# A change to a kernel

A Trainium2 kernel in raw Bass. Each change is traced through the code before it is run; then its result is given, and at the end why.

## The inputs

The reference program's inputs, by name, type and shape:

~~~text
L0_attn_x: float32 [8, 512, 128]
L0_attn_Wq: float32 [128, 128]
L0_attn_bq: float32 [128]
L0_attn_Wk: float32 [128, 128]
L0_attn_bk: float32 [128]
L0_attn_Wv: float32 [128, 128]
L0_attn_bv: float32 [128]
L0_attn_Wo: float32 [128, 128]
L0_attn_bo: float32 [128]
L0_ffn_W1: float32 [8, 128, 512]
L0_ffn_b1: float32 [8, 512]
L0_ffn_W2: float32 [8, 512, 128]
L0_ffn_b2: float32 [8, 128]
L0_ffn_Wr: float32 [128, 8]
L0_ffn_br: float32 [8]
L1_attn_Wq: float32 [128, 128]
L1_attn_Wk: float32 [128, 128]
L1_attn_Wv: float32 [128, 128]
L1_attn_Wo: float32 [128, 128]
L1_ffn_router_w: float32 [16, 128]
L1_ffn_router_b: float32 [16]
L1_ffn_w1: float32 [16, 128, 512]
L1_ffn_b1: float32 [16, 512]
L1_ffn_w2: float32 [16, 512, 128]
L1_ffn_b2: float32 [16, 128]
~~~

## The kernel

This version passes the check below. Parts that the changes do not touch are left out, as marked.

~~~python
from contextlib import ExitStack
import concourse.bass as bass
import numpy as np
from concourse import mybir
ALU = mybir.AluOpType
ACT = mybir.ActivationFunctionType
F32 = mybir.dt.float32
BF16 = mybir.dt.bfloat16
I32 = mybir.dt.int32
U32 = mybir.dt.uint32
AX_X = mybir.AxisListType.X
P = 128
D = 128
BATCHES, SEQ = 8, 512
TOKENS = BATCHES * SEQ
NT = TOKENS // P
GT = SEQ // P
NG = NT // GT
HEADS = 16
HD = D // HEADS
DFF = 512
FC = DFF // P
LN_EPS = 1e-5
CAPACITY = -(-5 * TOKENS * 2 // (4 * 16))
E0, S0 = 8, 2
# ... lines 26 to 30 left out
REGION = TOKENS + S0 * P
SPARE = MOE[0]["tiles"] * S0 * P - PAIRS
ROW = D + 1
TAG = 65536.0
NEG = -3.0e38
WROW = FC * P + FC * D + FC + D
FFN0, ATTN, FFN1, LINATTN = range(4)
SUBLAYERS = [FFN0, ATTN, FFN0, FFN1, LINATTN, FFN1]
PARTS = 3
# ... lines 40 to 43 left out
HALF = 64
GROUPS = NG * 4
QK_RING = 4
HI_RING = 3
AHEAD = 2
XCHUNKS = 4
RING = 4
PAIR = 2
def constant_layout():
    at, out = 0, {}
    for name, n in [("ident", P), ("before", P), ("ones", P), ("tokid", NT), ("eoff", E1),
                    ("region", E1), ("jtab", 16), ("tile", MOE[0]["tiles"]),
# ... lines 56 to 92 left out
    at, out = 0, {}
# ... lines 94 to 97 left out
def build(nc, x_in, cst_in, w_in, ex0_in, ex1_in, out):
# ... lines 99 to 102 left out
    with ctx:
        def sb(name, shape, dt=F32):
            return ctx.enter_context(nc.sbuf_tensor(name, shape, dt))
        def sem(name):
            return ctx.enter_context(nc.semaphore(name))
        X = sb("X", [P, NT, D])
        CST = sb("CST", [P, CN])
        WT = sb("WT", [P, WN])
        BST = sb("BST", [P, NT, 6])
        LN = sb("LN", [P, 12, NT])
        MEAN, RSTD = LN[:, 0, :], LN[:, 1, :]
        YC = sb("YC", [P, 2, 2, GT, D])
        GATE = sb("GATE", [P, 2, NT])
        XS = sb("XS", [P, 2, GT, D])
        XT = sb("XT", [P, 2, SEQ])
        PS = ctx.enter_context(nc.psum_tensor("PS", [P, 8 * 512], F32))
        def bank(n, a=0, b=512):
            return PS[:, 512 * n + a:512 * n + b]
        def cst(name):
            a, n = CL[name]
            return CST[:, a:a + n]
        def wt(name):
            a, n = WL[name]
            return WT[:, a:a + n]
        ident = cst("ident")
        ARENA = 157 * 256 + 128
        arena = sb("arena", [P, ARENA])
        class Carver:
            def __init__(self):
                self.at = 0
            def __call__(self, shape, dt=F32, rows=P):
# ... lines 134 to 138 left out
                self.at += n
                if dt != F32:
                    v = v.bitcast(dt)
                names = "abcde"[:len(shape)]
                if len(shape) > 1:
                    v = v.rearrange(f"p ({' '.join(names)}) -> p {' '.join(names)}",
# ... lines 145 to 151 stand in the diff
        PL = cv([2, GT, E1])
        MB = cv([2, GT, E1], BF16)
        SUM = cv([2, E1], BF16)
        SUMF = cv([E1])
        R1 = cv([20, NT])
        SLOT = cv([2, NT], U32)
        RE = cv([8, E0])
        ETF = cv([MOE[0]["tiles"]])
        ET = cv([MOE[0]["tiles"]], I32)
        TT = cv([MOE[0]["tiles"], E0])
        TW = cv([MOE[0]["tiles"], E0])
        TSF = cv([2, MOE[0]["tiles"]])
# ... lines 164 to 169 stand in the diff
        HT = cv([PAIR, FC, S1 * P])
        YS = cv([RING, S1, D])
# ... lines 172 to 177 stand in the diff
        KH = cv([HI_RING, 2, SEQ], BF16)
        at_weights = cv.at
        PT = cv([2, 4, GT, SEQ])
        at_main = cv.at
        VA = cv([NT, HEADS, HD + 1])
# ... lines 183 to 186 left out
        OT = cv([SEQ])
        RD = cv([GT, 4])
        AO = cv([GT, D])
        AT = cv([SEQ])
        cv.at = at_weights
# ... lines 192 to 196 left out
        cv = Carver()
# ... lines 198 to 202 left out
        LKF = cv([2, GT, D])
        LV = cv([2, GT, D + 1])
# ... lines 205 to 207 left out
        LAO = cv([2, GT, D])
        LAT = cv([2, SEQ])
        ZERO = sb("ZERO", [P, S0, ROW])
        ones_bf = sb("ones_bf", [P, P], BF16)
        before_bf = sb("before_bf", [P, P], BF16)
        BUFS = [nc.dram_tensor("dispatched0", (E0 * REGION + SPARE, ROW), F32).ap(),
                nc.dram_tensor("dispatched1", (E1 * REGION, ROW), F32).ap()]
        YK = nc.dram_tensor("expert_out", (PAIRS + SLOTS, D), F32).ap()
        QKD = nc.dram_tensor("qk_parts", (BATCHES, 2, PARTS, P, SEQ), BF16).ap()
        s_x = [sem(f"x_loaded{c}") for c in range(XCHUNKS)]
        s_cst, s_wt = sem("cst_loaded"), sem("weights_loaded")
        s_zero, s_cleared = sem("zeros_made"), sem("scratch_cleared")
        s_dve, s_pool_chain = sem("dve_step"), sem("pool_step")
# ... lines 221 to 226 stand in the diff
        s_mask, s_rank = sem("chosen_ready"), sem("ranks_done")
        s_counts, s_tiles, s_tails = sem("counts_done"), sem("tiles_ready"), sem("tails_cleared")
        s_slot, s_disp = sem("slots_ready"), sem("rows_dispatched")
# ... lines 230 to 247 left out
        s_nmf, s_nmp, s_nmt = sem("negmax_ready"), sem("negmax_transposed"), sem("negmax_copied")
        s_av, s_ot = sem("av_done"), sem("av_copied")
        s_tp, s_td = sem("av_transposed"), sem("av_normalised")
        s_ap, s_at, s_op, s_od = sem("ao_transposed"), sem("at_copied"), sem("wo_done"), sem("residual_done")
# ... lines 252 to 257 left out
        def ffn_of(L):
            return sum(k in (FFN0, FFN1) for k in SUBLAYERS[:L])
# ... lines 260 to 269 left out
        def scattered0(f, r):
            return sum(rounds(j, r) * moe_of(j)["S"] * 16 for j in range(f))
        def chunks_held(S):
            return 4 if S * P <= 512 else 2
        def hidden_chunk(S, q):
            n = chunks_held(S)
            at = 2048 // n * (q % n)
# ... lines 277 to 284 stand in the diff
            def __call__(self, ins):
                ins.then_inc(self.s, 1)
                self.n += 1
                self.eng.wait_ge(self.s, self.n)
            def many(self, *all_ins):
                for ins in all_ins:
                    ins.then_inc(self.s, 1)
                self.n += len(all_ins)
                self.eng.wait_ge(self.s, self.n)
        @block.sync
        def _(sp):
            xs, n = x_in.rearrange("(t p) d -> p t d", p=P), NT // XCHUNKS
            for c in range(XCHUNKS):
                if c == 1:
                    sp.dma_start(CST[:, :], cst_in).then_inc(s_cst, 16)
                    sp.dma_start(WT[:, :], w_in).then_inc(s_wt, 16)
                sp.dma_start(X[:, n * c:n * c + n, :], xs[:, n * c:n * c + n, :]).then_inc(s_x[c], 16)
            sp.wait_ge(s_zero, 1)
# ... lines 303 to 308 left out
            def fetch(L, i, u):
                f = ffn_of(L)
                src = YK[0:PAIRS, :].rearrange("(k t p) c -> p k t c", k=2, p=P)
                if not (isinstance(i, int) and i == 0):
                    sp.wait_ge(s_comb, i * 2 + (f * NG + u - 1))
# ... lines 314 to 320 left out
            def moe(L):
# ... lines 322 to 325 left out
                S, tiles, ex = m["S"], m["tiles"], ex_in[SUBLAYERS[L] == FFN1]
                buf = BUFS[0 if S == S0 else 1]
                if S == S0:
                    sp.wait_ge(s_tiles, first_kind(f) + 1)
                    for e in range(E0):
                        end = sp.value_load(CNT[0:1, e:e + 1], min_val=e * REGION, max_val=e * REGION + TOKENS)
                        sp.dma_start(buf[bass.ds(end, S0 * P), :].rearrange("(p r) c -> p r c", p=P),
                                     ZERO[:, :, :]).then_inc(s_tails, 16)
                    sp.wait_ge(s_tails, 16 * E0 * (first_kind(f) + 1))
                sp.wait_ge(s_disp, 16 * 2 * NT * (f + 1))
                if f == 0:
                    sp.wait_ge(s_cleared, CLEARED)
                def load(i, c):
                    tau, r = i * RING + c, c % RING
                    if S == S0:
                        row = sp.value_load(TS[0:1, bass.ds(tau, 1)], min_val=0, max_val=E0 * REGION + SPARE - S0 * P)
                        e = sp.value_load(ET[0:1, bass.ds(tau, 1)], min_val=0, max_val=E0 - 1)
                    else:
                        row, e = tau * REGION, tau
                    if not (isinstance(i, int) and i == 0 and c < RING):
                        sp.wait_ge(s_yc, T0 + tau - (RING - 1))
# ... lines 347 to 422 left out
            def deliver(i, u):
                t0 = i * (2 * GT) + u * GT
                sp.wait_ge(s_comb, i * 2 + (NG * ffn_of(L) + u + 1))
                sp.dma_start(res[:, bass.ds(t0, GT), :], X[:, bass.ds(t0, GT), :]).then_inc(s_out, 16)
# ... lines 427 to 431 left out
            deliver(NG // 2 - 1, 1)
            sp.wait_ge(s_out, 16 * NG)
# ... lines 434 to 439 stand in the diff
                S, tiles = m["S"], m["tiles"]
# ... lines 441 to 447 stand in the diff
                    for k in range(2):
                        pool.indirect_dma_start(buf, bass.IndirectOffsetOnAxis(ap=SLOT[:, k, t:t + 1], axis=0),
                                                XR[:, k, t, :], None).then_inc(s_disp, 16)
# ... lines 451 to 463 left out
            def attention(L):
                pool.wait_ge(s_comb, NG * (ffn_of(L) - 1) + 1)
# ... lines 466 to 468 left out
                for i in range(0, NG // 2):
                    for u in range(2):
                        pool.wait_ge(s_rope, i * 8 + (4 * u + 4))
                        pool.tensor_tensor(QF[:, u], QF[:, u], QT[:, :, :], ALU.add).then_inc(s_rot, 1)
                        pool.wait_ge(s_hi, i * 2 + u + 1)
# ... lines 474 to 479 stand in the diff
                elif kind == ATTN:
                    attention(L)
# ... lines 482 to 488 stand in the diff
                    act.wait_ge(s_var, i * 2 + (dev0(L) + u + 1))
                    cols = bass.ds(i * (2 * GT) + u * GT, GT)
# ... lines 491 to 497 stand in the diff
                S, tiles = m["S"], m["tiles"]
                func = ACT.Gelu_apprx_tanh if SUBLAYERS[L] == FFN0 else ACT.Gelu
# ... lines 500 to 502 left out
                def rows(i, u, more=True):
                    transposed_group(L, i, u)
                    act.activation(XR[:, :, bass.ds(i * 2 * GT + u * GT, GT), 0:D],
                                   XS[:, u].unsqueeze(1).to_broadcast((P, 2, GT, D)), ACT.Copy)\
# ... lines 507 to 517 stand in the diff
                    tau, r = i * RING + c, c % RING
                    for q in range(FC):
                        act.wait_ge(s_h, tau * FC + (T0 * FC + q + 1))
# ... lines 521 to 532 left out
            def attention(L):
# ... lines 534 to 537 left out
                def split(i, u):
# ... lines 539 to 541 left out
                    act.activation(QP[:, u, 0], QF[:, u], ACT.Copy).then_inc(s_hi, 1)
                    act.wait_ge(s_r1, i * 2 + (u + 1))
                    act.activation(QP[:, u, 1], QR[:, u], ACT.Copy).then_inc(s_mid, 1)
                def step(i):
                    ahead(i, 1)
                    split(i, 0)
                    ahead(i + 1, 0)
                    split(i, 1)
# ... lines 550 to 556 left out
                def exp(G, j, k):
                    act.wait_ge(s_e, 16 * G + 4 * j + k + 1)
                    if k == 0 and j == 0 and G >= 2:
                        act.wait_ge(s_av, G - 1)
# ... lines 561 to 570 stand in the diff
                    if j == 1 and 0 <= G + 1 < GROUPS:
                        act.wait_ge(s_nmp, G + 2)
                        if G >= 0:
                            act.wait_ge(s_nmi[G % QK_RING], 32 * (G // QK_RING + 1))
                        act.activation(NMT[0:32, :], bank(7, 0, P)[0:32, :], ACT.Copy).then_inc(s_nmt, 1)
                    if j == 3 and 0 <= G - 1 < GROUPS:
                        act.wait_ge(s_av, G)
                        if G > 1:
                            act.wait_ge(s_tp, G - 1)
                        act.activation(OT[:, :], bank(6), ACT.Copy).then_inc(s_ot, 1)
# ... lines 581 to 587 stand in the diff
                deviation(L)
                def front(i, u):
                    n = i * 2 + (u + 1)
# ... lines 591 to 595 left out
                    act.activation(LV[:, u, :, 0:D],
                                   PS[:, 1024:2048].rearrange("p (a b) -> p a b", a=GT)[:, :, D:2 * D],
                                   ACT.Copy).then_inc(s_lv, 1)
# ... lines 599 to 601 left out
                def back(i, u):
                    n = i * 2 + (u + 1)
                    act.wait_ge(s_la, n)
                    act.activation(LAT[:, u], bank(7), ACT.Copy).then_inc(s_lat, 1)
# ... lines 606 to 629 left out
        def _(pe):
            pe.wait_ge(s_cst, 16)
            pe.wait_ge(s_wt, 16)
            def transpose_group(L, i, u):
                pe.wait_ge(s_xs, i * 2 + (NG * L + u + 1))
                for j in range(GT):
                    mm = pe.transpose(bank(u, P * j, P * j + P), XS[:, u, j, :], ident)
                mm.then_inc(s_tr, 1)
            def moe(L):
                f = ffn_of(L)
                m, T0 = moe_of(f), TILES0[ffn_of(L)]
                E, S, tiles = m["E"], m["S"], m["tiles"]
                wr = wt("r0" if SUBLAYERS[L] == FFN0 else "r1")
                N = S * P
                def logits(i, u):
                    pe.wait_ge(s_xt, i * 2 + (NG * L + u + 1))
                    if not (isinstance(i, int) and i == 0):
                        pe.wait_ge(s_lgc, i * 2 + (NG * f + u - 1))
                    for j in range(GT):
                        mm = pe.matmul(bank(2 + u, E * j, E * j + E), XT[:, u, P * j:P * j + P], wr,
                                       start=True, stop=True)
                    mm.then_inc(s_lg, 1)
                def ranks(i, u):
                    pe.wait_ge(s_mask, i * 2 + (NG * f + u + 1))
                    m_ = MB[:, u].rearrange("p a b -> p (a b)")[:, 0:GT * E]
# ... lines 655 to 659 left out
                    pe.matmul(bank(4 + u, 0, GT * E).rearrange("p (a b) -> p a b", b=E), ones_bf[:, :],
                              SUM[:, u, 0:E].unsqueeze(1).to_broadcast((P, GT, E)), start=False, stop=True)\
                      .then_inc(s_rank, 1)
                def step(i, u):
                    ranks(i, u)
                    if not (isinstance(i, int) and i == NG // 2 - 1 and u == 1):
# ... lines 666 to 681 stand in the diff
                    pe.wait_ge(s_tiles, first_kind(f) + 1)
                pe.wait_ge(s_slot, NG * (f + 1))
                def turn(i, c):
# ... lines 685 to 688 left out
                    for s in range(S):
                        mm = pe.transpose(bank(4, P * s, P * s + P), XP[:, r, s, 0:D], ident)
                    mm.then_inc(s_xpt, 1)
                def hidden(i, c):
# ... lines 693 to 695 left out
                    for q in range(FC):
                        if not (isinstance(i, int) and i == 0 and c == 0 and q < chunks_held(S)):
                            pe.wait_ge(s_g, tau * FC + (T0 * FC + q + 1 - chunks_held(S)))
                        for a in range(0, N, 512):
                            b = min(N, a + 512)
                            mm = pe.matmul(hidden_chunk(S, q)[:, a:b],
# ... lines 702 to 731 left out
            def attention(L):
# ... lines 733 to 745 left out
                def step(i):
                    front(i, 0)
                    transpose_group(L, i, 1)
                    front(i, 1)
                    transpose_group(L, i + 1, 0)
# ... lines 751 to 772 left out
                def weigh(G, k):
# ... lines 774 to 777 left out
                    for j in range(4):
                        mm = pe.matmul(bank(6)[32 * j:32 * j + HD + 1, :], VA[:, G // 4 * GT + k, G % 4 * 4 + j, :],
                                       PT[:, G % 2, j, k, :], start=(k == 0), stop=(k == GT - 1))
                    if k == GT - 1:
                        mm.then_inc(s_av, 1)
# ... lines 783 to 786 left out
                def turn_values(G):
                    pe.wait_ge(s_ot, G + 1)
                    for a in range(GT):
                        mm = pe.transpose(bank(7, P * a, P * a + P), OT[:, P * a:P * a + P], ident)
                    mm.then_inc(s_tp, 1)
                def turn_out(b):
                    pe.wait_ge(s_td, 4 * b + 4)
                    for a in range(GT):
                        mm = pe.transpose(bank(7, P * a, P * a + P), AO[:, a, :], ident)
                    mm.then_inc(s_ap, 1)
                def project(b):
                    pe.wait_ge(s_at, b + 1)
                    for a in range(GT):
# ... lines 800 to 808 stand in the diff
                        scores(G, j, 0)
                        scores(G, j, 1)
                    if has_w:
                        weigh(G - 1, j)
                    if has_e:
                        scores(G, j, 2)
                        scores(G, j, 3)
                    if has_m:
                        H = G + AHEAD
                        if j == 0:
                            pe.wait_ge(s_st[H % QK_RING], LOADS * (H // QK_RING + 1))
                            pe.wait_ge(s_hi_in[H % HI_RING], HI_LOADS * (H // HI_RING + 1))
# ... lines 821 to 850 stand in the diff
                    transpose_group(L, i, u)
                def f2(i, u):
                    n = i * 2 + (u + 1)
                    pe.wait_ge(s_xt, n + NG * L)
                    pe.matmul(bank(4), wt("lq"), XT[:, u, :], start=True, stop=True).then_inc(s_lq, 1)
                def f3(i, u):
# ... lines 857 to 860 left out
                    for j in range(GT):
                        mm = pe.matmul(KVb[:, j, :], XT[:, u, P * j:P * j + P], wt("lkv"), start=True, stop=True)
                    mm.then_inc(s_lk, 1)
                def b1(i, u):
# ... lines 865 to 868 left out
                    for j in range(GT):
                        mm = pe.matmul(bank(4, 0, D + 1), LKF[:, u, j, :], LV[:, u, j, :],
# ... lines 871 to 928 left out
        def _(dve):
            chain = Chain(dve, s_dve)
            def group_stats(t0):
                for j in range(GT):
                    ins = dve.bn_stats(BST[:, bass.ds(t0 + j, 1), :].rearrange("p a b -> p (a b)"),
                                       X[:, bass.ds(t0 + j, 1), :].rearrange("p a b -> p (a b)"))
                return ins
            def variance(L, cols, steps):
                me, m2e, mo, m2o = [BST[:, cols, k] for k in (1, 2, 4, 5)]
# ... lines 938 to 945 left out
                dve.tensor_scalar(a[6], a[8], 1.0 / D, LN_EPS, ALU.mult, ALU.add).then_inc(s_var, 1)
            def scaling(L, cols, n, steps):
                a = [LN[:, k, cols] for k in range(12)]
                dve.wait_ge(s_sd, n + (dev0(L) + 1))
                steps(dve.reciprocal(a[9], a[7]))
                steps(dve.tensor_tensor(a[10], a[9], a[9], ALU.mult))
                steps(dve.tensor_tensor(a[11], a[10], a[6], ALU.mult))
# ... lines 953 to 959 stand in the diff
                f = ffn_of(L)
                dve.wait_ge(s_yin[u], i * 32 + 32 * (NG // 2 * f + 1))
                t0 = i * (2 * GT) + GT * u
                for k in range(2):
                    for j in range(GT):
                        xt = X[:, bass.ds(t0 + j, 1), :].rearrange("p a b -> p (a b)")
                        ins = dve.scalar_tensor_tensor(
# ... lines 967 to 970 left out
                    else:
                        ins.then_inc(s_comb, 1)
            def arrive(L, i, u, steps):
                if fused(L):
                    t0 = i * (2 * GT) + GT * u
                    if L:
                        combine(L - 1, i, u, steps)
                        dve.wait_ge(s_comb, i * 2 + (NG * ffn_of(L - 1) + u + 1))
                    steps(group_stats(t0))
                    variance(L, bass.ds(t0, GT), steps)
            def scale(L, i, u, steps):
                if fused(L):
                    scaling(L, bass.ds(i * (2 * GT) + GT * u, GT), i * 2 + u, steps)
            def front_steps(L):
                return (7 if L == 0 else 8) + 5 if fused(L) else 0
            def normalise(L, i, u, *waits):
                for s, n in waits:
                    dve.wait_ge(s, n)
                for j in range(GT):
                    t = i * (2 * GT) + (GT * u + j)
                    ins = dve.tensor_scalar(XS[:, u, j, :], X[:, bass.ds(t, 1), :].rearrange("p a b -> p (a b)"),
                                            MEAN[:, bass.ds(t, 1)], RSTD[:, bass.ds(t, 1)],
                                            ALU.subtract, ALU.mult)
                ins.then_inc(s_xs, 1)
            def moe(L):
                f = ffn_of(L)
                m, T0 = moe_of(f), TILES0[ffn_of(L)]
# ... lines 998 to 1007 stand in the diff
                    else:
                        n = i * 2 + (u - 1)
                        normalise(L, i, u, (s_tr, n + NG * L), (s_row, n + NG * f))
                lg = LG[:, :, 0:E]
                w = [RT[k][:, :, 0:E] for k in range(3)]
                oh = [OH[:, k, :, 0:E] for k in range(2)]
# ... lines 1014 to 1016 left out
                def choose(i, u, steps):
                    t0 = i * (2 * GT) + GT * u
                    def best(k, scores):
                        m_, i_ = r[k][:, bass.ds(t0, GT)], r[2 + k][:, bass.ds(t0, GT)]
                        steps(dve.tensor_reduce(m_, scores, AX_X, ALU.max))
                        steps(dve.tensor_tensor(w[0], scores, m_.unsqueeze(2).to_broadcast((P, GT, E)), ALU.is_equal))
                        steps(dve.tensor_tensor(w[1], w[0], every("eoff"), ALU.mult))
                        steps(dve.tensor_reduce(i_, w[1], AX_X, ALU.min))
                        steps(dve.tensor_tensor(oh[k], every("eoff"), i_.unsqueeze(2).to_broadcast((P, GT, E)),
                                                ALU.is_equal))
                    n = i * 2 + (NG * f + u + 1)
                    dve.wait_ge(s_lg, n)
                    dve.tensor_tensor(lg, bank(2 + u, 0, GT * E).rearrange("p (a b) -> p a b", a=GT), rb, ALU.add)\
                       .then_inc(s_lgc, 1)
                    dve.wait_ge(s_lgc, n)
                    best(0, lg)
                    steps(dve.scalar_tensor_tensor(out=w[2], in0=oh[0], scalar=NEG, in1=lg,
                                                   op0=ALU.mult, op1=ALU.add))
                    best(1, w[2])
                    m_ = MB[:, u].rearrange("p a b -> p (a b)")[:, 0:GT * E].rearrange("p (a b) -> p a b", a=GT)
                    dve.tensor_tensor(m_, oh[0], oh[1], ALU.add).then_inc(s_mask, 1)
                    dve.wait_ge(s_mask, n)
                    steps(dve.tensor_reduce(SUMF[:, 0:E], m_.rearrange("p a b -> p b a"), AX_X, ALU.add))
                    steps(dve.tensor_tensor(SUM[:, 1 - u, 0:E], SUM[:, u, 0:E], SUMF[:, 0:E], ALU.add))
                def place(i, u, steps):
                    t0 = i * (2 * GT) + GT * u
                    dve.wait_ge(s_rank, i * 2 + (NG * f + u + 1))
                    steps(dve.tensor_tensor(w[0], bank(4 + u, 0, GT * E).rearrange("p (a b) -> p a b", a=GT),
                                            every("region"), ALU.add))
                    steps(dve.tensor_tensor(PL[:, :, :, 0:E], OH[:, :, :, 0:E],
# ... lines 1047 to 1076 stand in the diff
                                            cst("jtab").unsqueeze(1).to_broadcast((P, E, 16)), ALU.is_gt))
                    dve.tensor_tensor(CNT[:, :], n_e, cst("region")[:, 0:E], ALU.add).then_inc(s_dve, 1)
                    chain.n += 1
                    chain(dve.tensor_reduce(RE[:, 0, :], JT[:, :, :], AX_X, ALU.add))
                    chain(dve.tensor_tensor_scan(RE[:, 1, :], cst("ones")[:, 0:E], RE[:, 0, :], 0.0,
# ... lines 1082 to 1091 left out
                    dve.tensor_tensor(TS[:, :], TSF[:, 0, :], cst("tilerow"), ALU.add).then_inc(s_tiles, 1)
                dve.tensor_tensor(r[4], r[1], r[0], ALU.subtract).then_inc(s_gap, 1)
# ... lines 1094 to 1158 left out
            def attention(L):
                rc, rs = cst("rope_c"), cst("rope_s")
                def norm(i, u):
                    if isinstance(i, int) and i == 0:
                        normalise(L, i, u)
                    else:
                        normalise(L, i, u, (s_tr, i * 2 + (NG * L + u - 1)))
# ... lines 1166 to 1183 left out
                def step(i, u, i2, u2):
                    arrive(L, i2, u2, chain)
                    rope(i, u)
                    scale(L, i2, u2, chain)
                    norm(i2, u2)
# ... lines 1189 to 1209 left out
                def negmax(G):
# ... lines 1211 to 1216 left out
                    dve.scalar_tensor_tensor(out=NMF[:, 1, :], in0=mx, scalar=-1.0, in1=NMB[:, :],
                                             op0=ALU.mult, op1=ALU.subtract).then_inc(s_nmf, 1)
                def normalised(G):
# ... lines 1220 to 1223 left out
                    if gg == 0 and G >= 4:
                        dve.wait_ge(s_ap, G // 4)
                    dve.tensor_tensor(AO.rearrange("p a (h d) -> p a h d", h=HEADS)[:, :, 4 * gg:4 * gg + 4, :],
                                      sums[:, :, :, 0:HD],
                                      RD.unsqueeze(3).to_broadcast((P, GT, 4, HD)), ALU.mult)\
                       .then_inc(s_td, 1)
                def residual(b):
                    dve.wait_ge(s_op, b + 1)
                    xb = X[:, b * GT:b * GT + GT, :]
                    dve.tensor_tensor(xb, bank(7).rearrange("p (a b) -> p a b", a=GT), xb, ALU.add)\
# ... lines 1234 to 1247 stand in the diff
                            maxima(G + AHEAD, j, 1)
                        if j == 3 and G + AHEAD < GROUPS:
                            negmax(G + AHEAD)
                dve.wait_ge(s_od, NG)
# ... lines 1252 to 1323 left out
            dve.tensor_copy(before_bf[:, :], cst("before"))
            chain(dve.tensor_copy(ones_bf[:, :], cst("ones")))
# ... lines 1326 to 1383 left out
~~~

## The check

Each version is built for the chip and then run in the instruction-level simulator with its race detector on. The run must end, and the outputs must be finite and agree with the reference within bounds. A version can fail by a data race, a semaphore race, a deadlock, NaN or inf, wrong values, a read of memory that it has not written, or a refusal by the build. The simulator fills memory that was never written with NaN and refuses most reads of bytes that still belong to an earlier tile.

## Change 1, to the kernel above

~~~diff
--- before.py
+++ after.py
@@ -145,7 +145,6 @@
                                     **{k: s for k, s in zip(names[:-1], shape[:-1])})
                 return v
         cv = Carver()
-        XR = cv([2, NT, ROW])
         LG = cv([GT, E1])
         RT = [cv([GT, E1]) for _ in range(3)]
         OH = cv([2, GT, E1])
@@ -164,6 +163,10 @@
         TS = cv([MOE[0]["tiles"]], I32)
         CNT = cv([E0], I32)
         JT = cv([E0, 16])
+        XRB = cv([2, 2, GT, ROW])
+        RKB = cv([2, GT * E0])
+        shared = cv.at
+        XR = cv([2, NT, ROW])
         WE = cv([RING, WROW])
         XP = cv([RING, S1, ROW])
         XPT = cv([PAIR, S1 * P])
@@ -172,6 +175,7 @@
         IDF = cv([RING, 3, S1])
         ID = cv([RING, S1], U32)
         cv = Carver()
+        cv.at = shared
         QS = cv([QK_RING, 4, SEQ], BF16)
         KS = cv([QK_RING, 4, SEQ], BF16)
         QH = cv([HI_RING, 2, SEQ], BF16)
@@ -221,6 +225,7 @@
         s_var, s_sd = sem("variance_ready"), sem("deviation_ready")
         s_xs, s_tr, s_xt = sem("xs_ready"), sem("xs_transposed"), sem("xt_ready")
         s_row = sem("rows_copied")
+        s_stats, s_rk = sem("batch_stats_ready"), sem("ranks_copied")
         s_lg, s_lgc = sem("logits_done"), sem("logits_copied")
         s_gap, s_ex = sem("score_gap_ready"), sem("gap_exp_ready")
         s_sum = sem("choices_summed")
@@ -277,8 +282,10 @@
             return PS[:, at:at + S * P]
         def fused(L):
             return L == 0 or SUBLAYERS[L - 1] in (FFN0, FFN1) and SUBLAYERS[L] in FUSED
+        def hidden_route(L):
+            return L > 0 and SUBLAYERS[L - 1] == ATTN
         def dev0(L):
-            return sum(NG if fused(j) else 1 for j in range(L))
+            return sum(0 if hidden_route(j) else NG if fused(j) else 1 for j in range(L))
         class Chain:
             def __init__(self, eng, s):
                 self.eng, self.s, self.n = eng, s, 0
@@ -434,6 +441,7 @@
         @block.gpsimd
         def _(pool):
             nc.gpsimd.memset(ZERO[:, :, :], 0.0).then_inc(s_zero, 1)
+            chain = Chain(pool, s_pool_chain)
             def moe(L):
                 f = ffn_of(L)
                 m, T0 = moe_of(f), TILES0[ffn_of(L)]
@@ -441,7 +449,7 @@
                 buf = BUFS[0 if S == S0 else 1]
                 if S == S1:
                     pool.wait_ge(s_cleared, CLEARED)
-                for t in range(NT):
+                for t in range(0 if hidden_route(L) else NT):
                     if t % GT == 0:
                         pool.wait_ge(s_row, NG * f + t // GT + 1)
                         pool.wait_ge(s_slot, NG * f + t // GT + 1)
@@ -474,6 +482,69 @@
                         pool.tensor_tensor(QR[:, u], QF[:, u], QP[:, u, 0], ALU.subtract).then_inc(s_r1, 1)
                         pool.wait_ge(s_mid, i * 2 + u + 1)
                         pool.tensor_tensor(QP[:, u, 2], QR[:, u], QP[:, u, 1], ALU.subtract).then_inc(s_lo, 1)
+                chain(pool.memset(SUM[:, 0], 0.0))
+                for r in range(NG):
+                    route(L + 1, r)
+            def route(L, r):
+                f, u, t0, E = ffn_of(L), r % 2, r * GT, E0
+                cols = slice(t0, t0 + GT)
+                me, m2e, mo, m2o = [BST[:, cols, k] for k in (1, 2, 4, 5)]
+                a = [LN[:, k, cols] for k in range(12)]
+                R = [R1[:, k, cols] for k in range(20)]
+                rows = XRB[:, u]
+                w = RKB[:, u, :].rearrange("p (a b) -> p a b", a=GT)
+                half = PL[:, 0, :, 0:E]
+                n = NG * f + r + 1
+                pool.wait_ge(s_stats, r + 1)
+                chain.many(pool.tensor_tensor(a[2], me, mo, ALU.add),
+                           pool.tensor_tensor(a[3], me, mo, ALU.subtract),
+                           pool.tensor_tensor(a[4], m2e, m2o, ALU.add))
+                chain.many(pool.tensor_scalar(a[0], a[2], 0.5, None, ALU.mult),
+                           pool.tensor_tensor(a[5], a[3], a[3], ALU.mult))
+                chain(pool.tensor_scalar(a[8], a[5], D / 4.0, None, ALU.mult))
+                chain(pool.tensor_tensor(a[10], a[8], a[4], ALU.add))
+                chain(pool.tensor_scalar(a[6], a[10], 1.0 / D, LN_EPS, ALU.mult, ALU.add))
+                chain(pool.tensor_scalar(a[9], a[6], -0.5, None, ALU.pow))
+                if r >= 2:
+                    pool.wait_ge(s_disp, 16 * (2 * NT * f + 2 * GT * (r - 1)))
+                for k in range(2):
+                    pool.tensor_scalar(rows[:, k, :, D], cst("tokid")[:, cols], TAG * (f + 1) + k * TOKENS, None,
+                                       ALU.add).then_inc(s_pool_chain, 1)
+                    chain.n += 1
+                chain(pool.tensor_tensor(a[10], a[9], a[9], ALU.mult))
+                chain(pool.tensor_tensor(a[11], a[10], a[6], ALU.mult))
+                chain(pool.tensor_scalar(a[10], a[11], -0.5, 1.5, ALU.mult, ALU.add))
+                chain(pool.tensor_tensor(a[1], a[9], a[10], ALU.mult))
+                for j in range(GT):
+                    ins = pool.tensor_scalar(rows[:, 0, j, 0:D], X[:, t0 + j, :], MEAN[:, t0 + j:t0 + j + 1],
+                                             RSTD[:, t0 + j:t0 + j + 1], ALU.subtract, ALU.mult)
+                ins.then_inc(s_xs, 1)
+                pool.wait_ge(s_xs, NG * L + r + 1)
+                pool.tensor_copy(rows[:, 1, :, 0:D], rows[:, 0, :, 0:D]).then_inc(s_row, 1)
+                m_ = MB[:, u].rearrange("p a b -> p (a b)")[:, 0:GT * E].rearrange("p (a b) -> p a b", a=GT)
+                pool.wait_ge(s_mask, n)
+                chain(pool.tensor_tensor(half[:, 0:2], m_[:, 0:2], m_[:, 2:4], ALU.add))
+                chain(pool.tensor_tensor(SUMF[:, 0:E], half[:, 0], half[:, 1], ALU.add))
+                more = pool.tensor_tensor(SUM[:, 1 - u, 0:E], SUM[:, u, 0:E], SUMF[:, 0:E], ALU.add)
+                if r == NG - 1:
+                    more.then_inc(s_sum, 1)
+                else:
+                    chain(more)
+                pool.wait_ge(s_rk, r + 1)
+                chain(pool.tensor_tensor(w, w, cst("region")[:, 0:E].unsqueeze(1).to_broadcast((P, GT, E)), ALU.add))
+                chain(pool.tensor_tensor(PL[:, :, :, 0:E], OH[:, :, :, 0:E],
+                                         w.unsqueeze(1).to_broadcast((P, 2, GT, E)), ALU.mult))
+                chain(pool.tensor_tensor(PL[:, :, :, 8:12], PL[:, :, :, 0:4], PL[:, :, :, 4:8], ALU.add))
+                chain(pool.tensor_tensor(PL[:, :, :, 12:14], PL[:, :, :, 8:10], PL[:, :, :, 10:12], ALU.add))
+                chain(pool.tensor_tensor(R1[:, 9:11, cols].unsqueeze(3), PL[:, :, :, 12:13], PL[:, :, :, 13:14],
+                                         ALU.add))
+                pool.tensor_copy(SLOT[:, :, cols], R1[:, 9:11, cols]).then_inc(s_slot, 1)
+                pool.wait_ge(s_slot, n)
+                pool.wait_ge(s_row, n)
+                for j in range(GT):
+                    for k in range(2):
+                        pool.indirect_dma_start(BUFS[0], bass.IndirectOffsetOnAxis(ap=SLOT[:, k, t0 + j:t0 + j + 1], axis=0),
+                                                rows[:, k, j, :], None).then_inc(s_disp, 16)
             for L, kind in enumerate(SUBLAYERS):
                 if kind in (FFN0, FFN1):
                     moe(L)
@@ -482,7 +553,7 @@
         @block.scalar
         def _(act):
             def deviation(L, i=None, u=0):
-                if i is None and not fused(L):
+                if i is None and not fused(L) and not hidden_route(L):
                     act.wait_ge(s_var, dev0(L) + 1)
                     act.activation(LN[:, 7, :], LN[:, 6, :], ACT.Sqrt).then_inc(s_sd, 1)
                 elif i is not None and fused(L):
@@ -491,7 +562,7 @@
                     act.activation(LN[:, 7, cols], LN[:, 6, cols], ACT.Sqrt).then_inc(s_sd, 1)
             def transposed_group(L, i, u):
                 act.wait_ge(s_tr, i * 2 + (NG * L + u + 1))
-                act.activation(XT[:, u, :], bank(u), ACT.Copy).then_inc(s_xt, 1)
+                act.activation(XT[:, u % 2, :], bank(7 if hidden_route(L) else u), ACT.Copy).then_inc(s_xt, 1)
             def moe(L):
                 f = ffn_of(L)
                 m, T0 = moe_of(f), TILES0[ffn_of(L)]
@@ -507,11 +578,12 @@
                        .then_inc(s_row, 1)
                     if more:
                         deviation(L, i + 1, u)
-                for i in range(0, NG // 2 - 1):
-                    rows(i, 0)
-                    rows(i, 1)
-                rows(NG // 2 - 1, 0, False)
-                rows(NG // 2 - 1, 1, False)
+                if not hidden_route(L):
+                    for i in range(0, NG // 2 - 1):
+                        rows(i, 0)
+                        rows(i, 1)
+                    rows(NG // 2 - 1, 0, False)
+                    rows(NG // 2 - 1, 1, False)
                 act.wait_ge(s_gap, f + 1)
                 act.activation(R1[:, 5, :], R1[:, 4, :], ACT.Exp).then_inc(s_ex, 1)
                 def gelus(i, c):
@@ -561,10 +633,16 @@
                     act.activation(PT[:, G % 2, j, k, :], bank(4 + k % 2),
                                    ACT.Exp, scale=float(1.0 / np.sqrt(HD))).then_inc(s_exp, 1)
                 def step(G, j):
+                    b, g = G // 4, G % 4
                     has_e = 0 <= G < GROUPS
-                    if j == 0 and G >= 6 and G % 4 == 2:
-                        act.wait_ge(s_ap, G // 4)
+                    if j == 0 and g == 2 and 1 <= b <= NG:
+                        act.wait_ge(s_ap, b)
                         act.activation(AT[:, :], bank(7), ACT.Copy).then_inc(s_at, 1)
+                    if j == 3 and g == 0 and 0 <= b - 2 < NG:
+                        transposed_group(L + 1, 0, b - 2)
+                    if j == 3 and g == 2 and 0 <= b - 2 < NG:
+                        act.wait_ge(s_rank, NG * ffn_of(L + 1) + b - 1)
+                        act.activation(RKB[:, b % 2, :], bank(7, 0, GT * E0), ACT.Copy).then_inc(s_rk, 1)
                     if has_e:
                         exp(G, j, 0)
                         exp(G, j, 1)
@@ -581,7 +659,7 @@
                     if has_e:
                         exp(G, j, 2)
                         exp(G, j, 3)
-                for G in range(-AHEAD, GROUPS + 4):
+                for G in range(-AHEAD, GROUPS + 7):
                     for j in range(4):
                         step(G, j)
             def linear(L):
@@ -666,16 +744,17 @@
                         logits(i + u, 1 - u)
                     if not (isinstance(i, int) and i == NG // 2 - 1):
                         transpose_group(L, i + 1, u)
-                transpose_group(L, 0, 0)
-                transpose_group(L, 0, 1)
-                logits(0, 0)
-                step(0, 0)
-                step(0, 1)
-                for i in range(1, NG // 2 - 1):
-                    step(i, 0)
-                    step(i, 1)
-                step(NG // 2 - 1, 0)
-                step(NG // 2 - 1, 1)
+                if not hidden_route(L):
+                    transpose_group(L, 0, 0)
+                    transpose_group(L, 0, 1)
+                    logits(0, 0)
+                    step(0, 0)
+                    step(0, 1)
+                    for i in range(1, NG // 2 - 1):
+                        step(i, 0)
+                        step(i, 1)
+                    step(NG // 2 - 1, 0)
+                    step(NG // 2 - 1, 1)
                 if S == S0:
                     pe.wait_ge(s_sum, first_kind(f) + 1)
                     pe.matmul(bank(6, 0, E), ones_bf[:, :], SUM[:, 0, 0:E], start=True, stop=True).then_inc(s_counts, 1)
@@ -800,9 +879,34 @@
                         mm = pe.matmul(bank(7, P * a, P * a + P), AT[:, P * a:P * a + P], wt("wo"),
                                        start=True, stop=True)
                     mm.then_inc(s_op, 1)
-                def step(G, j):
+                fr = ffn_of(L + 1)
+                def turn_rows(r):
+                    pe.wait_ge(s_xs, NG * (L + 1) + r + 1)
+                    for a in range(GT):
+                        mm = pe.transpose(bank(7, P * a, P * a + P), XRB[:, r % 2, 0, a, 0:D], ident)
+                    mm.then_inc(s_tr, 1)
+                def route_logits(r):
+                    pe.wait_ge(s_xt, NG * (L + 1) + r + 1)
+                    for a in range(GT):
+                        mm = pe.matmul(bank(7, E0 * a, E0 * a + E0), XT[:, r % 2, P * a:P * a + P], wt("r0"),
+                                       start=True, stop=True)
+                    mm.then_inc(s_lg, 1)
+                def route_ranks(r):
+                    pe.wait_ge(s_mask, NG * fr + r + 1)
+                    m_ = MB[:, r % 2].rearrange("p a b -> p (a b)")[:, 0:GT * E0]
+                    pe.matmul(bank(7, 0, GT * E0), before_bf[:, :], m_, start=True, stop=False)
+                    for a in range(GT - 1):
+                        pe.matmul(bank(7, E0 * (a + 1), E0 * GT).rearrange("p (a b) -> p a b", b=E0), ones_bf[:, :],
+                                  m_[:, E0 * a:E0 * a + E0].unsqueeze(1).to_broadcast((P, GT - 1 - a, E0)),
+                                  start=False, stop=False)
+                    pe.matmul(bank(7, 0, GT * E0).rearrange("p (a b) -> p a b", b=E0), ones_bf[:, :],
+                              SUM[:, r % 2, 0:E0].unsqueeze(1).to_broadcast((P, GT, E0)), start=False, stop=True)\
+                      .then_inc(s_rank, 1)
+                def step(G, j, read):
                     b, g = G // 4, G % 4
+                    r = b - 2
                     has_e, has_m, has_w = 0 <= G < GROUPS, G + AHEAD < GROUPS, 0 <= G - 1 < GROUPS
+                    has_r = 0 <= r < NG
                     if has_e:
                         if j == 0:
                             pe.wait_ge(s_nmi[G % QK_RING], 32 * (G // QK_RING + 1))
@@ -821,30 +925,38 @@
                         maxima(H, j, 0)
                         maxima(H, j, 1)
                     if j == 0 and 0 <= G + 1 < GROUPS:
-                        if G >= 2:
-                            pe.wait_ge(s_td, G - 2)
-                        if g == 2 and b >= 1:
-                            pe.wait_ge(s_at, b)
-                        if g == 3 and b >= 1:
-                            pe.wait_ge(s_od, b)
+                        if read:
+                            pe.wait_ge(*read)
                         negmax(G + 1)
+                        read = (s_nmt, G + 2)
                     if j == 1 and 0 <= G - 2 < GROUPS:
-                        if G + 1 < GROUPS:
-                            pe.wait_ge(s_nmt, G + 2)
-                        else:
-                            pe.wait_ge(s_td, G - 2)
-                        if g == 3 and b >= 1:
-                            pe.wait_ge(s_od, b)
+                        if read:
+                            pe.wait_ge(*read)
                         turn_values(G - 2)
+                        read = (s_td, G - 1)
+                    if j == 2 and g == 0 and has_r:
+                        pe.wait_ge(*read)
+                        turn_rows(r)
+                        read = (s_xt, NG * (L + 1) + r + 1)
+                    if j == 2 and g == 2 and has_r:
+                        pe.wait_ge(*read)
+                        route_ranks(r)
+                        read = (s_rk, r + 1)
+                    if j == 3 and g == 0 and has_r:
+                        route_logits(r)
+                        read = (s_lgc, NG * fr + r + 1)
                     if j == 3 and g == 1 and 1 <= b <= NG:
                         turn_out(b - 1)
+                        read = (s_at, b)
                     if j == 3 and g == 2 and 1 <= b <= NG:
-                        if G - 2 < GROUPS:
-                            pe.wait_ge(s_td, G - 1)
+                        pe.wait_ge(*read)
                         project(b - 1)
-                for G in range(-AHEAD, GROUPS + 4):
+                        read = (s_od, b)
+                    return read
+                read = None
+                for G in range(-AHEAD, GROUPS + 7):
                     for j in range(4):
-                        step(G, j)
+                        read = step(G, j, read)
             def linear(L):
                 KVb = PS[:, 1024:2048].rearrange("p (a b) -> p a b", a=GT)
                 def f1(i, u):
@@ -953,7 +1065,7 @@
                 steps(dve.tensor_scalar(a[10], a[11], -0.5, 1.5, ALU.mult, ALU.add))
                 steps(dve.tensor_tensor(a[1], a[9], a[10], ALU.mult))
             def finish_stats(L):
-                if not fused(L):
+                if not fused(L) and not hidden_route(L):
                     variance(L, slice(0, NT), chain)
                     scaling(L, slice(0, NT), 0, chain)
             def combine(L, i, u, steps):
@@ -998,10 +1110,11 @@
                 E, S, tiles = m["E"], m["S"], m["tiles"]
                 tag = TAG * (f + 1)
                 rb = wt("rb0" if SUBLAYERS[L] == FFN0 else "rb1").rearrange("p (a b) -> p a b", a=GT)
-                for k in range(2):
-                    dve.tensor_scalar(XR[:, k, :, D], cst("tokid"), tag + k * TOKENS, None, ALU.add)\
-                       .then_inc(s_dve, 1)
-                    chain.n += 1
+                if not hidden_route(L):
+                    for k in range(2):
+                        dve.tensor_scalar(XR[:, k, :, D], cst("tokid"), tag + k * TOKENS, None, ALU.add)\
+                           .then_inc(s_dve, 1)
+                        chain.n += 1
                 def norm(i, u):
                     if isinstance(i, int) and i == 0:
                         normalise(L, i, u)
@@ -1047,30 +1160,32 @@
                                             w[0].unsqueeze(1).to_broadcast((P, 2, GT, E)), ALU.mult))
                     steps(dve.tensor_reduce(R1[:, 9:11, bass.ds(t0, GT)], PL[:, :, :, 0:E], AX_X, ALU.add))
                     dve.tensor_copy(SLOT[:, :, bass.ds(t0, GT)], R1[:, 9:11, bass.ds(t0, GT)]).then_inc(s_slot, 1)
-                for u in range(2):
-                    arrive(L, 0, u, chain)
-                    scale(L, 0, u, chain)
-                    norm(0, u)
-                chain(dve.memset(SUM[:, 0], 0.0))
-                if L == 0:
-                    for c in range(1, XCHUNKS):
-                        dve.wait_ge(s_x[c], 16)
-                for i in range(0, NG // 2 - 1):
+                if not hidden_route(L):
                     for u in range(2):
-                        choose(i, u, chain)
-                        arrive(L, i + 1, u, chain)
-                        if fused(L):
-                            place(i, u, chain)
-                            scale(L, i + 1, u, chain)
-                            norm(i + 1, u)
-                        else:
-                            norm(i + 1, u)
-                            place(i, u, chain)
-                for u in range(2):
-                    choose(NG // 2 - 1, u, chain)
-                    place(NG // 2 - 1, u, chain)
+                        arrive(L, 0, u, chain)
+                        scale(L, 0, u, chain)
+                        norm(0, u)
+                    chain(dve.memset(SUM[:, 0], 0.0))
+                    if L == 0:
+                        for c in range(1, XCHUNKS):
+                            dve.wait_ge(s_x[c], 16)
+                    for i in range(0, NG // 2 - 1):
+                        for u in range(2):
+                            choose(i, u, chain)
+                            arrive(L, i + 1, u, chain)
+                            if fused(L):
+                                place(i, u, chain)
+                                scale(L, i + 1, u, chain)
+                                norm(i + 1, u)
+                            else:
+                                norm(i + 1, u)
+                                place(i, u, chain)
+                    for u in range(2):
+                        choose(NG // 2 - 1, u, chain)
+                        place(NG // 2 - 1, u, chain)
                 if E == E0:
-                    dve.tensor_copy(RE[:, 7, 0:1], cst("ones")[:, 0:1]).then_inc(s_sum, 1)
+                    if not hidden_route(L):
+                        dve.tensor_copy(RE[:, 7, 0:1], cst("ones")[:, 0:1]).then_inc(s_sum, 1)
                     dve.wait_ge(s_counts, first_kind(f) + 1)
                     n_e = bank(6, 0, E)
                     chain(dve.tensor_tensor(JT[:, :, :], n_e.unsqueeze(2).to_broadcast((P, E, 16)),
@@ -1234,14 +1349,50 @@
                        .then_inc(s_od, 1)
                     dve.wait_ge(s_od, b + 1)
                     chain(dve.tensor_tensor(xb, xb, wt("bo").unsqueeze(1).to_broadcast((P, GT, D)), ALU.add))
-                    chain(group_stats(b * GT))
-                for G in range(-AHEAD, GROUPS + 4):
+                    group_stats(b * GT).then_inc(s_stats, 1)
+                def choose(r, part):
+                    E, u, n = E0, r % 2, NG * ffn_of(L + 1) + r + 1
+                    cols = slice(r * GT, r * GT + GT)
+                    lg = LG[:, :, 0:E]
+                    w = [RT[k][:, :, 0:E] for k in range(3)]
+                    oh = [OH[:, k, :, 0:E] for k in range(2)]
+                    R = [R1[:, k, cols] for k in range(4)]
+                    eoff = cst("eoff")[:, 0:E].unsqueeze(1).to_broadcast((P, GT, E))
+                    def largest(k, scores):
+                        chain(dve.tensor_reduce(R[k], scores, AX_X, ALU.max))
+                        chain(dve.tensor_tensor(w[0], scores, R[k].unsqueeze(2).to_broadcast((P, GT, E)), ALU.is_equal))
+                    def first(k):
+                        chain(dve.tensor_tensor(w[1], w[0], eoff, ALU.mult))
+                        chain(dve.tensor_reduce(R[2 + k], w[1], AX_X, ALU.min))
+                        chain(dve.tensor_tensor(oh[k], eoff, R[2 + k].unsqueeze(2).to_broadcast((P, GT, E)),
+                                                ALU.is_equal))
+                    if part == 0:
+                        dve.wait_ge(s_lg, n)
+                        dve.tensor_tensor(lg, bank(7, 0, GT * E).rearrange("p (a b) -> p a b", a=GT),
+                                          wt("rb0").rearrange("p (a b) -> p a b", a=GT), ALU.add).then_inc(s_lgc, 1)
+                        dve.wait_ge(s_lgc, n)
+                        largest(0, lg)
+                    if part == 1:
+                        if r > 0:
+                            dve.wait_ge(s_slot, n - 1)
+                        first(0)
+                    if part == 2:
+                        chain(dve.scalar_tensor_tensor(out=w[2], in0=oh[0], scalar=NEG, in1=lg,
+                                                       op0=ALU.mult, op1=ALU.add))
+                        largest(1, w[2])
+                    if part == 3:
+                        first(1)
+                        m_ = MB[:, u].rearrange("p a b -> p (a b)")[:, 0:GT * E].rearrange("p (a b) -> p a b", a=GT)
+                        dve.tensor_tensor(m_, oh[0], oh[1], ALU.add).then_inc(s_mask, 1)
+                for G in range(-AHEAD, GROUPS + 7):
                     b, g = G // 4, G % 4
                     for j in range(4):
                         if G + AHEAD < GROUPS:
                             maxima(G + AHEAD, j, 0)
                         if j == 0 and g == 3 and 1 <= b <= NG:
                             residual(b - 1)
+                        if g == 1 and 0 <= b - 2 < NG:
+                            choose(b - 2, j)
                         if j == 2 and 0 <= G - 2 < GROUPS:
                             normalised(G - 2)
                         if G + AHEAD < GROUPS:
~~~

### Trace

1. The diff in order.
- Arena: XR moves behind the routing scratch; new XRB `[2,2,GT,ROW]` and RKB `[2,32]`. The attention carver starts at `shared`.
- New semaphores s_stats, s_rk. `hidden_route`, and `dev0` counts 0 for such a layer.
- Pool: a chain, no XR dispatch for a hidden layer, a SUM memset, and `route(L+1, r)` for r = 0..7 (BST, LN, XRB, PL, SUM, R1, SLOT, s_disp).
- ACT: deviation and XR rows skipped; XT copied from bank 7, RKB copied from bank 7; loop runs to GROUPS+7.
- PE: MoE front skipped; turn_rows, route_logits and route_ranks in bank 7; the waits become a carried `read`.
- DVE: finish_stats, tag writes, choose/place skipped; residual increments s_stats; choose split into four parts.

2. Space. Taking E1 as 16 and 40 tiles, the shared scratch is about 2352 floats, XRB 2·2·4·129 = 2064, RKB 64, so `shared` is about 4480. Attention adds QS and KS 4096 each, QH and KH 1536 each, PT 16384, VA 4608, OT/RD/AO/AT 1552: about 38288 of ARENA = 40320. The carves in lines 183 to 186 are left out, so the total cannot be formed. No refusal is shown.

3. Which layers are hidden? SUBLAYERS[1] is ATTN, so only L = 2, an FFN0 with f = 1. `dev0(3)` skips layer 2, and finish_stats and deviation both skip it. The s_var and s_sd counts agree.

4. Do the Pool operands respect the engine? Pool cannot touch PSUM. Route reads BST, LN, X, MB, OH, RKB, SUM and constants, all SBUF; the ranks reach it through ACT's copy `RKB[:, b % 2, :]` of bank 7. Legal in that respect.

5. Bank 7 hand-over, middle batch r = 2, b = 4. At G = 16: negmax in j=0, then turn_values(14) in j=1 after s_nmt; turn_rows(2) in j=2 waits s_td >= 15; ACT copies XT in j=3, then route_logits waits s_xt. At G = 17 negmax waits s_lgc, turn_values follows, turn_out(3) in j=3. At G = 18 negmax waits s_at >= 4; after turn_values(16) comes route_ranks(2), then project(3) waits s_rk >= 3. At G = 19 negmax waits s_od >= 4. turn_out at g = 1 has no `read` wait of its own, but it waits `s_td, 4 * b + 4` = 16 for b = 3. turn_values(15) is read by the normalised(15) increment, which is s_td 16. Closed.

6. Deadlock? residual(r) is at g=3 of b = r+1 and increments s_stats to r+1; route(r) then writes XRB; turn_rows(r) is at b = r+2. The ACT copy comes at j=3 after PE's j=2. DVE choose parts run in g=1 and route_ranks in g=2. For r = 7, b = 9, G = 36..38, and GROUPS+7 = 39 covers all. DVE part 1 waits for s_slot of r-1, whose ranks were issued four groups earlier. No cycle appears.

7. Could route_ranks read SUM too early? It waits only s_mask for r. SUM[r%2] came from Pool in round r-1, before the s_slot increment; DVE waits `s_slot, n - 1` before first(0) and later raises s_mask. For r = 0 the Pool memset is chained before s_xs. After r = 7, `1 - u` = 0, matching the counts matmul's SUM[:,0] behind s_sum. Closed through the chain.

8. RKB[u] and XT[u] reuse: round r-2 of Pool finished its w work before s_slot, which DVE awaited before later masks; PE's old XT read ended before s_lg. OH is rewritten only after s_slot of r-1. These close as well.

9. XRB reuse. Each round issues 4·2 = 8 indirect DMAs reading `rows[:, k, j, :]`, each incrementing s_disp by 16: 128 per round. The guard is `pool.wait_ge(s_disp, 16 * (2 * NT * f + 2 * GT * (r - 1)))`. Base is 16·64·1 = 1024. For r = 2 the wait is 1024+128 = 1152, intended to mean that round 0 has landed. What has been issued by then? Rounds 0 and 1, up to 1024+256 = 1280. Was round 0 awaited before round 1 was issued? r = 1 has no s_disp wait at all, and s_slot and s_row concern Pool compute.

10. So for r = 2 the value 1152 can be made from part of round 0 and part of round 1. The Trainium skill's DMA page says that 16 engines post their +1 independently and that two DMAs in flight on one semaphore let a threshold pass before the earlier DMA has landed. Issue order on the Pool queue does not keep round 1's increments out of this count. Does other progress close it? Pool also waits s_stats >= 3, but that comes from PE/DVE residual work with no link to dispatch. At r = 3 the wait is 1280 with 1408 issued; at r = 7 it is 1792 with 1920 issued. Each is an intermediate threshold with the newer round in flight.

11. What follows the wait is `pool.tensor_scalar(rows[:, k, :, D], ...)` into XRB[u], then the normalised rows. Round r-2's DMA may still read that buffer. The total that SP awaits, `16 * 2 * NT * (f + 1)` = 2048, is sound, since all 64 have landed then. The loads elsewhere use one semaphore per slot, as in `s_nmi[G % QK_RING]` and `s_yin[u]`; s_disp is split by no slot.

12. Remaining: WE and XP loads of layer 2 follow the full s_disp and so the last route. The linear buffers start at 0 and now cover LG to XRB, but layer 3's routing is over before the combine, and layer 5's statistics need the final residual. No certain fault shows, though part of the linear code is left out.

13. Forecast: the ambiguous s_disp threshold exists in every build, first at r = 2. It precedes the resulting overwrite of XRB, so a semaphore race ranks above the data race that it permits. Values would likely be right on a benign schedule, but the detector is on.

Verdict before the run: it fails with a semaphore race (chance of passing: 17 in 100).

### Result

The version was refused by the build.

~~~text
AssertionError: tensor_scalar on nc.gpsimd: op0=pow and op1=bypass must each be one of bypass, add, subtract, mult, max, min, is_equal, is_gt, is_ge, is_le, is_lt, the Pool engine's TENSOR_SCALAR op set (neuron-cc: NCC_IXCG966 "Instruction engine check failed (Pool)"; a bit-vector op pair is a Vector-engine-only form there, NCC_IBIR766). not_equal and the bit-vector ops run on nc.vector.tensor_scalar; divide, pow, mod and abs_max on neither engine's tensor_scalar
  line 441, in build: @block.gpsimd
  line 552, in _: attention(L)
  line 487, in attention: route(L + 1, r)
  line 507, in route: chain(pool.tensor_scalar(a[9], a[6], -0.5, None, ALU.pow))
~~~

## Trying a fix

The build refuses ALU.pow in Pool's TENSOR_SCALAR at file line 507, inside route; its op set lacks divide too. The change put pow there as the first estimate of 1/sqrt(a[6]), which the following Newton step needs. The repair must supply that estimate by another instruction. ACT's Sqrt and dve.reciprocal already do this in deviation and scaling, so both return per batch: s_var and s_sd each gain NG counts, which dev0 must include, and a new semaphore hands a[9] to Pool. Batch r sits at G = 4(r+2), j = 0 for ACT and j = 1 for DVE, before turn_rows at j = 2. No other printed Pool op leaves the set. Steps 9 and 10 hold as well: at r = 2, 1280 increments are issued and 1152 awaited, so the wait becomes all issued.

~~~diff
--- before.py
+++ after.py
@@ -227,4 +227,5 @@
         s_row = sem("rows_copied")
         s_stats, s_rk = sem("batch_stats_ready"), sem("ranks_copied")
+        s_inv = sem("deviation_inverted")
         s_lg, s_lgc = sem("logits_done"), sem("logits_copied")
         s_gap, s_ex = sem("score_gap_ready"), sem("gap_exp_ready")
@@ -286,5 +287,5 @@
             return L > 0 and SUBLAYERS[L - 1] == ATTN
         def dev0(L):
-            return sum(0 if hidden_route(j) else NG if fused(j) else 1 for j in range(L))
+            return sum(NG if hidden_route(j) or fused(j) else 1 for j in range(L))
         class Chain:
             def __init__(self, eng, s):
@@ -504,8 +505,8 @@
                 chain(pool.tensor_scalar(a[8], a[5], D / 4.0, None, ALU.mult))
                 chain(pool.tensor_tensor(a[10], a[8], a[4], ALU.add))
-                chain(pool.tensor_scalar(a[6], a[10], 1.0 / D, LN_EPS, ALU.mult, ALU.add))
-                chain(pool.tensor_scalar(a[9], a[6], -0.5, None, ALU.pow))
+                pool.tensor_scalar(a[6], a[10], 1.0 / D, LN_EPS, ALU.mult, ALU.add).then_inc(s_var, 1)
+                pool.wait_ge(s_inv, r + 1)
                 if r >= 2:
-                    pool.wait_ge(s_disp, 16 * (2 * NT * f + 2 * GT * (r - 1)))
+                    pool.wait_ge(s_disp, 16 * (2 * NT * f + 2 * GT * r))
                 for k in range(2):
                     pool.tensor_scalar(rows[:, k, :, D], cst("tokid")[:, cols], TAG * (f + 1) + k * TOKENS, None,
@@ -641,4 +642,8 @@
                     if j == 3 and g == 0 and 0 <= b - 2 < NG:
                         transposed_group(L + 1, 0, b - 2)
+                    if j == 0 and g == 0 and 0 <= b - 2 < NG:
+                        act.wait_ge(s_var, dev0(L + 1) + b - 1)
+                        cols = slice((b - 2) * GT, (b - 1) * GT)
+                        act.activation(LN[:, 7, cols], LN[:, 6, cols], ACT.Sqrt).then_inc(s_sd, 1)
                     if j == 3 and g == 2 and 0 <= b - 2 < NG:
                         act.wait_ge(s_rank, NG * ffn_of(L + 1) + b - 1)
@@ -1394,4 +1399,8 @@
                         if g == 1 and 0 <= b - 2 < NG:
                             choose(b - 2, j)
+                        if j == 1 and g == 0 and 0 <= b - 2 < NG:
+                            dve.wait_ge(s_sd, dev0(L + 1) + b - 1)
+                            cols = slice((b - 2) * GT, (b - 1) * GT)
+                            dve.reciprocal(LN[:, 9, cols], LN[:, 7, cols]).then_inc(s_inv, 1)
                         if j == 2 and 0 <= G - 2 < GROUPS:
                             normalised(G - 2)
~~~

Pool keeps only listed ops, and a[9] arrives by three ordered hand-overs. Each wait is on work issued at an earlier step, so no cycle appears; dev0(3) rises by 8 with the 8 new increments on s_var and s_sd. The dispatch wait now counts everything issued. Remaining risks are one more semaphore, the left-out ACT and DVE lines, and faults in the rest of the large change that the refusal hid. Chance of passing: 66 in 100.

The patched version passed the check.

The run confirms that the patched version builds and passes the check, though it was not run on a chip. For the check the patch cures the refusal. It gives up Pool-only statistics, and the `s_disp` wait makes round r-1's DMAs land before round r refills the other half of `XRB`; a semaphore for each half would keep that overlap. No run tested the `s_disp` hunk alone, so its need is not proven.

## Why change 1 failed

The deciding rule comes from the build's own message: a Pool `tensor_scalar` takes only the operations of its listed set. The `None` in the refused call is an absent second scalar and is allowed, so pow alone is at fault. The assertion comes before any program exists. Before the change these lines were protected because Pool had no such step: ACT took the square root of `LN[:, 6, :]` and DVE the reciprocal.

On a chip. The build refuses this version, so no program exists and nothing reaches a chip.

The trace in hindsight. Step 4 is true in what it states but too narrow. It asked whether the Pool operands respect the engine, tested only for PSUM, and never checked an operation, so the trace missed the refusal. `ALU.pow` is the only pow in the new Pool code; the other arithmetic operations in `route` are add, subtract or mult. The earlier detour through `ACT.Sqrt` and `dve.reciprocal` was a hint to check whether the new operation is legal.

Steps 9 to 11 are arithmetically right: 1152 is awaited with 1280 possible, 1280 with 1408, and 1792 with 1920. The DMA page says that two DMAs in flight on one semaphore can fill an earlier threshold. That fault remains a prediction, because the build stopped first and the patched version changed the threshold together with the pow. It waits for `16 * (2 * NT * f + 2 * GT * r)`, which at `r` = 2 is 1280, all that has been issued by then.

Step 13 and the verdict are wrong in forecasting a semaphore race as the outcome, because this version is refused before any program exists.

Step 6 miscounts: `route_ranks(r-1)` is issued three groups before `choose(r, 1)`, not four. Its conclusion is unaffected.

To carry over. When a change adds an ALU operation or moves one to another engine, check it against the set that the particular instruction form accepts on that engine, as well as where its operands lie. The message here says that pow is in neither Pool's nor the Vector engine's `tensor_scalar` set.
